# A change to a kernel

A Trainium2 kernel in raw Bass. Each change is traced through the code before it is run; then its result is given, and at the end why.

## The inputs

From the reference program:

~~~python
kernel_name = 'mk_seq_preln_d1_jaxref_r8_61decb'
_drawn_inputs = setup_inputs
def setup_inputs(seed: int=0):
    np.random.seed(seed)
    _w = jnp.asarray
    def _L0_attn_setup():
        import jax, jax.numpy as jnp
        import numpy as np
        import math
        NH, NKV, D = (32, 8, 128)
        def _alibi_slopes(n):
            cp2 = 2 ** math.floor(math.log2(n))
            base = 2.0 ** (-8.0 / cp2)
            slopes = base ** np.arange(1, cp2 + 1, dtype=np.float32)
            if cp2 != n:
                extra_base = 2.0 ** (-4.0 / cp2)
                extra = extra_base ** np.arange(1, 1 + 2 * (n - cp2), 2, dtype=np.float32)
                slopes = np.concatenate([slopes, extra])
            return slopes.astype(np.float32)
        key = jax.random.key(seed)
        k1, k2, k3 = jax.random.split(key, 3)
        B, S, H = (4, 128, 512)
        qkv_out = NH * D + 2 * NKV * D
        return {'hidden_states': jax.random.normal(k1, (B, S, H), jnp.float32) * 0.02, 'w_qkv': jax.random.normal(k2, (H, qkv_out), jnp.float32) * 0.02, 'w_o': jax.random.normal(k3, (NH * D, H), jnp.float32) * 0.02}
    _L0_attn_in = _L0_attn_setup()
    def _L0_ffn_setup():
        import jax, jax.numpy as jnp
        import numpy as np
        IN_F = 512
        OUT_F = 512
        N_CLUSTERS = 64
        THRESHOLD = 0.01
        TEMPERATURE = 0.1
        BATCH, SEQ = (4, 256)
        key = jax.random.key(seed)
        k1, k2, k3, k4, k5 = jax.random.split(key, 5)
        s = 1.0 / np.sqrt(IN_F)
        return {'input': jax.random.normal(k1, (BATCH, SEQ, IN_F), dtype=jnp.float32), 'weight': jax.random.normal(k2, (OUT_F, IN_F), dtype=jnp.float32) * s, 'bias': jax.random.uniform(k3, (OUT_F,), dtype=jnp.float32, minval=-s, maxval=s), 'centroids': jax.random.normal(k4, (N_CLUSTERS, IN_F), dtype=jnp.float32) * s, 'assignments': jax.random.randint(k5, (OUT_F,), 0, N_CLUSTERS, dtype=jnp.int32)}
    _L0_ffn_in = _L0_ffn_setup()
    _d = {'L0_attn_hidden_states': _L0_attn_in['hidden_states'], 'L0_attn_w_qkv': _L0_attn_in['w_qkv'], 'L0_attn_w_o': _L0_attn_in['w_o'], 'L0_ffn_weight': _L0_ffn_in['weight'], 'L0_ffn_bias': _L0_ffn_in['bias'], 'L0_ffn_centroids': _L0_ffn_in['centroids'], 'L0_ffn_assignments': _L0_ffn_in['assignments']}
    _x0 = _d['L0_attn_hidden_states']
    _d['L0_attn_hidden_states'] = jax.random.normal(jax.random.fold_in(jax.random.key(seed), 1), (8, 256, 512), dtype=_x0.dtype)
    del _x0
    return _d
def setup_inputs(seed=0):
    import zlib
    import numpy as np
    out = dict(_drawn_inputs(seed))
    spreads = {}
    factors = {'L0_ffn_bias': 3.354}
    for name, (base, spread) in spreads.items():
        noise = np.random.default_rng([zlib.crc32(name.encode()), seed]).standard_normal(out[name].shape)
        drawn = base * np.exp(spread * noise) if base else spread * noise
        out[name] = jnp.asarray(drawn.astype(out[name].dtype))
    for name, factor in factors.items():
        out[name] = (out[name] * factor).astype(out[name].dtype)
    return out
~~~

## The kernel

This version passes the check below. Parts that the changes do not touch are left out, as marked.

~~~python
from contextlib import ExitStack
import concourse.bass as bass
from concourse import mybir
ALU = mybir.AluOpType
ACT = mybir.ActivationFunctionType
F32 = mybir.dt.float32
F32R = mybir.dt.float32r
BF16 = mybir.dt.bfloat16
I32 = mybir.dt.int32
AX_X = mybir.AxisListType.X
P = 128
BATCH, SEQ, HID = 8, 256, 512
NH, NKV, D = 32, 8, 128
HPG = NH // NKV
TOK = BATCH * SEQ
TILES = TOK // P
NC = HID // P
UT = 512
QUADS = TOK // UT
TPQ = UT // P
UNITS = NKV * QUADS
QKV_W = (HPG + 2) * D
SCALE = float(D) ** -0.5
LN_EPS = 1e-5
MASKED = -3.0e38
BIGGEST = 3.0e38
CLUSTERS = 64
INV_TEMP = 1.0 / 0.10000000149011612
THRESHOLD = 0.01
ALIBI_BASE = 2.0 ** (-8.0 / NH)
PROJ_OUTS = 6
CHUNKS = 6
SCORE_BANKS = 8
PROB_TILES = 6
QTILES = 4
def build(nc, x_in, w_qkv, w_o, w_ffn, b_ffn, cents, assign, out):
    ctx = ExitStack()
    with ctx:
        def sem(name):
            return ctx.enter_context(nc.semaphore(name))
        def sb(name, shape, dt, where=ctx):
            return where.enter_context(nc.sbuf_tensor(name, shape, dt))
        acc = sb("acc", [P, TILES * HID], F32)
        ident = sb("ident", [P, P], F32)
        stats = sb("stats", [P, TPQ, 6], F32)
        meanvar = sb("meanvar", [P, TPQ, 2], F32)
        rs = sb("rs", [P, 6, TPQ], F32)
# ... lines 48 to 58 left out
        wqkv_hi = sb("wqkv_hi", [P, NC, QKV_W], F32R, att)
        wqkv_lo = sb("wqkv_lo", [P, NC, QKV_W], F32R, att)
# ... lines 61 to 68 left out
        prob = sb("prob", [P, PROB_TILES, 512], F32, att)
# ... lines 70 to 79 left out
        x2T_hi, x2T_lo = xnT[:, 0, 0], xnT[:, 0, 1]
        wT_hi, wT_lo = xnT[:, 1, 0], xnT[:, 1, 1]
        cl_exp = dist
        ffn = ExitStack()
        w_raw = sb("w_raw", [P, NC, HID], F32, ffn)
        c_raw = sb("c_raw", [CLUSTERS, HID], F32, ffn)
        sb("gap", [P, 22 * 256], F32, ffn)
        selected = sb("selected", [P, TILES * HID], F32, ffn)
        cT_hi = sb("cT_hi", [P, NC, CLUSTERS], F32R, ffn)
        cT_lo = sb("cT_lo", [P, NC, CLUSTERS], F32R, ffn)
        bias_bc = sb("bias_bc", [P, HID], F32, ffn)
        quad_hits = sb("quad_hits", [P, QUADS * CLUSTERS], BF16, ffn)
        any_hit = sb("any_hit", [P, CLUSTERS], BF16, ffn)
        cluster_sel = sb("cluster_sel", [CLUSTERS, P], BF16, ffn)
        ffn.close()
        ps = ctx.enter_context(nc.psum_tensor("ps", [P, 8, 512], F32))
        PJ = (0, 1)
        TR = (2, 3)
        PV = (4, 5)
        SC = (6, 7)
# ... lines 100 to 111 left out
        wo_ready = sem("wo_ready")
# ... lines 113 to 135 left out
        cl_exp_done = sem("cl_exp_done")
# ... lines 137 to 142 left out
        ffn_step = sem("ffn_step")
        onehot_ready = sem("onehot_ready")
        qk_lo_done = sem("qk_lo_done")
        pT_lo_done = sem("pT_lo_done")
        oT_lo_done = sem("oT_lo_done")
        scores_biased = sem("scores_biased")
# ... lines 149 to 152 left out
        v_lo_done = sem("v_lo_done")
        added = sem("added")
        wT_lo_done = sem("wT_lo_done")
        cl_max_done = sem("cl_max_done")
        hits_done = sem("hits_done")
        dense_out = sem("dense_out")
        any_ready = sem("any_ready")
        csel_ready = sem("csel_ready")
        final = sem("final")
        block = ctx.enter_context(nc.Block())
        WT_BANKS = (SC[0], SC[1], PV[0], PV[1], TR[1])
        def group_count(u):
            return (u + QUADS) >> 2
        def quad_of(u):
            return u % QUADS
        def rows(q, j=0, n=TPQ):
            return bass.ds(q * (TPQ * HID) + j * HID, n * HID)
        def ln_part(quad, part, j):
            if isinstance(quad, int):
                return xnT[:, quad, part, :, j * P:(j + 1) * P]
            flat = xnT[:].rearrange("p q s c t -> p (q s c t)")
            at = quad * (2 * NC * UT) + part * (NC * UT)
            return flat[:, bass.ds(at, NC * UT)].rearrange("p (c t) -> p c t", c=NC)[:, :, j * P:(j + 1) * P]
        LN_AFTER_CHUNK = (0, 2, 2, 3)
        def score_slices(i):
            b, qt, pair = i // 4, i // 2 % 2, i % 2
            heads = (2 * pair, 2 * pair + 1)
            if qt == 0:
                return b, qt, [(h, (h % 2) * SEQ, 3 * b, h * P, 8 * b + h) for h in heads]
            return b, qt, [(h, (h % 2) * SEQ, 3 * b + 1 + pair, (h % 2) * SEQ, 8 * b + HPG + h) for h in heads]
        def chunk_blocks(c):
            b, part = c // 3, c % 3
            if part == 0:
                return b, 0, 0, [(3 * b, h * P) for h in range(HPG)]
            kt = part - 1
            return b, 1, kt, [(3 * b + 1 + h // 2, (h % 2) * SEQ + kt * P) for h in range(HPG)]
        @block.sync
        def _(sp):
            def load_qkv(g, c):
                rows = w_qkv[c * P:(c + 1) * P, :]
                slot = raw[:, c % 2, :]
                done = raw_loaded[c % 2]
                sp.dma_start(slot[:, 0:HPG * D], rows[:, bass.ds(g * (HPG * D), HPG * D)]).then_inc(done, 16)
                sp.dma_start(slot[:, HPG * D:HPG * D + D], rows[:, bass.ds(g * D + NH * D, D)]).then_inc(done, 16)
                sp.dma_start(slot[:, HPG * D + D:QKV_W], rows[:, bass.ds(g * D + (NH + NKV) * D, D)]).then_inc(done, 16)
            def load_o(g, h):
                rows = w_o[bass.ds(g * (HPG * D) + h * D, D), :]
                sp.dma_start(raw[:, h % 2, 0:HID], rows).then_inc(raw_loaded[h % 2], 16)
            def load_group(g, first):
                for n in range(2 * NC):
                    if not (first and n < 2):
                        sp.wait_ge(raw_split, g * (2 * NC) + n - 1)
                    load_qkv(g, n) if n < NC else load_o(g, n - NC)
            load_qkv(0, 0)
            sp.dma_start(acc[:, 0:TPQ * HID].rearrange("p (t d) -> p t d", t=TPQ),
                         x_in[0:UT, :].rearrange("(t p) d -> p t d", p=P)).then_inc(x_loaded[0], 16)
            load_qkv(0, 1)
            for n in range(2, 2 * NC):
                if n == NC:
                    sp.dma_start(prob[0:CLUSTERS, 4, :].bitcast(I32),
                                 assign.rearrange("(a n) -> a n", a=1).broadcast_to([CLUSTERS, HID])).then_inc(assign_loaded, 16)
                    for q in range(1, QUADS):
                        sp.dma_start(acc[:, q * TPQ * HID:(q + 1) * TPQ * HID].rearrange("p (t d) -> p t d", t=TPQ),
                                     x_in[q * UT:(q + 1) * UT, :].rearrange("(t p) d -> p t d", p=P)).then_inc(x_loaded[q], 16)
                sp.wait_ge(raw_split, n - 1)
                load_qkv(0, n) if n < NC else load_o(0, n - NC)
            with sp.Fori(1, NKV) as g:
                load_group(g, False)
            sp.wait_ge(qkv_mm, PROJ_OUTS * (UNITS - QUADS + 1))
            sp.dma_start(w_raw[:], w_ffn.rearrange("(t p) d -> p t d", p=P)).then_inc(wc_loaded, 16)
            sp.dma_start(c_raw[:], cents).then_inc(wc_loaded, 16)
            sp.wait_ge(raw_split, 2 * NC * NKV)
            sp.dma_start(bias_bc[:], b_ffn.rearrange("(a n) -> a n", a=1).broadcast_to([P, HID])).then_inc(bias_loaded, 16)
            for q in range(QUADS):
                sp.wait_ge(final, TPQ * (q + 1))
                sp.dma_start(out[q * UT:(q + 1) * UT, :].rearrange("(t p) d -> p t d", p=P),
                             acc[:, q * TPQ * HID:(q + 1) * TPQ * HID].rearrange("p (t d) -> p t d", t=TPQ)).then_inc(stored, 16)
            sp.wait_ge(stored, 16 * QUADS)
        @block.gpsimd
        def _(pool):
            pool.memset(ident[:], 0.0).then_inc(pool_step, 1)
            pool.memset(ones[:], 1.0).then_inc(ffn_consts, 1)
            pool.iota(cluster_id[:], [[0, 1]], base=0, channel_multiplier=1,
                      allow_small_or_imprecise_dtypes=True).then_inc(ffn_consts, 1)
            pool.iota(dist[:], [[-1, SEQ]], base=P, channel_multiplier=1,
                      allow_small_or_imprecise_dtypes=True).then_inc(pool_step, 1)
            pool.wait_ge(pool_step, 2)
            pool.affine_select(out=ident[:], in_=ident[:], compare_op=ALU.not_equal, fill=1.0, base=0,
                               pattern=[[-1, P]], channel_multiplier=1).then_inc(ident_ready, 1)
            pool.tensor_scalar(dist[:], dist[:], 1.0, None, ALU.max).then_inc(dist_sq, 1)
            def split(slot, width, hi, lo, count, first):
                pool.sem_inc(pool_marks, 1)
                if not first:
                    pool.tensor_scalar(hi, raw[:, slot, 0:width], 1.0, 1.0, ALU.mult, ALU.mult).then_inc(pool_step, 1)
                    pool.wait_ge(pool_step, count)
                return pool.tensor_tensor(lo, raw[:, slot, 0:width], hi.bitcast(F32), ALU.subtract)
            def split_qkv(g):
                for c in range(NC):
                    pool.wait_ge(raw_loaded[c % 2], g * 128 + 48 * (c // 2 + 1))
                    first = isinstance(g, int)
                    if first:
                        pool.wait_ge(w_hi_done, c + 1)
                    i = split(c % 2, QKV_W, wqkv_hi[:, c, :], wqkv_lo[:, c, :], g * (2 * NC) + SETUP + c + 1, first)
                    i.then_inc(raw_split, 1)
                pool.wait_ge(raw_split, g * (2 * NC) + NC)
                pool.sem_inc(wqkv_ready, 1)
            def split_o(g):
                for h in range(HPG):
                    pool.wait_ge(raw_loaded[h % 2], g * 128 + 96 + 16 * (h // 2 + 1))
                    i = split(h % 2, HID, wo_hi[:, h, :], wo_lo[:, h, :], g * (2 * NC) + SETUP + NC + h + 1, False)
                    i.then_inc(raw_split, 1)
                pool.wait_ge(raw_split, g * (2 * NC) + 2 * NC)
                pool.sem_inc(wo_ready, 1)
            SETUP = 2 - NC
            split_qkv(0)
            pool.wait_ge(dist_ready, 1)
            pool.affine_select(out=dist[:], in_=dist[:], compare_op=ALU.not_equal, fill=0.0, base=P,
                               pattern=[[-1, SEQ]], channel_multiplier=1).then_inc(dist_sq, 1)
            pool.wait_ge(dist_sq, 2)
            pool.affine_select(out=dist[:], in_=dist[:], compare_op=ALU.is_ge, fill=MASKED, base=P,
                               pattern=[[-1, SEQ]], channel_multiplier=1).then_inc(dist_sq, 1)
            pool.wait_ge(dist_sq, 3)
            for h in range(HPG):
                i = pool.tensor_scalar(bias[:, h, :], dist[:], ALIBI_BASE ** (h + 1), 1.0, ALU.mult, ALU.mult)
                i.then_inc(dist_sq, 1)
            pool.wait_ge(dist_sq, 3 + HPG)
            pool.sem_inc(bias_ready, 1)
            split_o(0)
            with pool.Fori(1, NKV) as g:
                pool.wait_ge(qkv_mm, g * (PROJ_OUTS * QUADS))
                split_qkv(g)
                pool.wait_ge(scores_biased, g * (SCORE_BANKS * QUADS))
                pool.sem_inc(pool_marks, 1)
                pool.tensor_scalar(bias[:], bias[:], ALIBI_BASE ** HPG, 1.0, ALU.mult, ALU.mult).then_inc(bias_ready, 1)
                pool.wait_ge(wo_mm, g * (4 * QUADS) + 4)
                split_o(g)
        @block.scalar
        def _(act):
# ... lines 291 to 293 left out
            def ln_root(L):
                act.wait_ge(var_ready, L + 1)
                act.activation(rs[:, 1, :], rs[:, 0, :], ACT.Sqrt).then_inc(std_ready, 1)
            def ln_hi(L, j, quad):
                act.wait_ge(ln_mm, L * TPQ + j + 1)
                act.activation(ln_part(quad, 0, j), ps[:, SC[j % 2], :].rearrange("p (c t) -> p c t", c=NC),
                               ACT.Copy).then_inc(ln_hi_done, 1)
            def proj_hi(u, i):
                act.wait_ge(qkv_mm, u * PROJ_OUTS + i + 1)
                src = ps[:, PJ[i % 2], :]
                if i == 0:
                    ins = act.activation(kT[:, :, 0, :], src.rearrange("p (t k) -> p t k", t=TPQ), ACT.Copy)
                elif i == PROJ_OUTS - 1:
                    ins = act.activation(vT[:], src, ACT.Copy)
                else:
                    ins = act.activation(qT_hi[:, i - 1, :], src, ACT.Copy, scale=SCALE)
                ins.then_inc(qkv_hi_done, 1)
            def pT_hi_part(u, c):
                act.wait_ge(pT_mm, u * CHUNKS + c + 1)
                act.activation(pT_hi[:, c % 2, :], ps[:, TR[c % 2], :], ACT.Copy).then_inc(pT_hi_done, 1)
            def oT_hi_part(u, k):
                act.wait_ge(pv_mm, u * QTILES + k + 1)
                act.activation(oT_hi[:, k % 3, :], ps[:, PV[k % 2], :], ACT.Copy).then_inc(oT_hi_done, 1)
            def exps(u, i):
                b, qt, heads = score_slices(i)
                act.wait_ge(scores_biased, u * SCORE_BANKS + i + 1)
                for h, _, tile, col, n in heads:
                    s = prob[:, tile, col:col + (qt + 1) * P]
                    ins = act.activation(s, s, ACT.Exp, bias=negmax[:, n:n + 1], scale=-1.0, accum_out=rowsum[:, n:n + 1])
                ins.then_inc(exp_done, 1)
            def cluster_exps(p):
                act.wait_ge(cl_max_done, p + 1)
                for j in range(TPQ):
                    ins = act.activation(cl_exp[:, j * CLUSTERS:(j + 1) * CLUSTERS],
                                         ps[:, TR[1], j * CLUSTERS:(j + 1) * CLUSTERS], ACT.Exp,
                                         bias=cl_bias[:, j:j + 1], scale=INV_TEMP, accum_out=cl_sum[:, j:j + 1])
                ins.then_inc(cl_exp_done, 1)
            def body(u, proj, attn, L=None, quad=None, p=None):
                for i in range(PROJ_OUTS):
                    if proj:
                        proj_hi(u, i)
                    if attn:
                        pT_hi_part(u, i)
                        if i in (1, 3, 4):
                            oT_hi_part(u, {1: 0, 3: 1, 4: 2}[i])
                    if L is not None:
                        if i == 1:
                            ln_root(L)
                        if i >= 4:
                            ln_hi(L, 2 * i - 8, quad)
                            ln_hi(L, 2 * i - 7, quad)
                if attn:
                    oT_hi_part(u, 3)
                if proj:
                    exps(u, 0)
                    act.wait_ge(v_mm, u + 1)
                    act.activation(v_hi[:], ps[:, TR[0], :].rearrange("p (t d) -> p t d", t=TPQ), ACT.Copy).then_inc(v_hi_done, 1)
                if p is not None:
                    cluster_exps(p)
                if proj:
                    for i in range(1, SCORE_BANKS):
                        exps(u, i)
            def first_w_hi(c):
                act.wait_ge(raw_loaded[c % 2], 48 * (c // 2 + 1))
                act.activation(wqkv_hi[:, c, :], raw[:, c % 2, :], ACT.Copy).then_inc(w_hi_done, 1)
# ... lines 359 to 375 left out
                               ACT.Copy).then_inc(wT_hi_done, 1)
            act.wait_ge(wT_mm, NC + 1)
            act.wait_ge(raw_split, 2 * NC * NKV)
            act.activation(cT_hi[:], ps[:, WT_BANKS[NC], 0:NC * CLUSTERS].rearrange("p (c n) -> p c n", c=NC),
                           ACT.Copy).then_inc(wT_hi_done, 1)
            with act.Fori(UNITS - 2, UNITS) as u:
                body(u, True, True, u - (UNITS - 6), 0, u - (UNITS - 2))
            body(UNITS, False, True, 6, 0, 2)
            ln_root(7)
            for j in range(TPQ):
                ln_hi(7, j, 0)
            cluster_exps(3)
        @block.vector
        def _(dve):
            steps = [0]
            def step(ins):
                steps[0] += 1
                ins.then_inc(dve_step, 1)
                dve.wait_ge(dve_step, steps[0])
            dve.sem_inc(pT_lo_done, CHUNKS)
            dve.sem_inc(oT_lo_done, QTILES)
            dve.sem_inc(added, QTILES)
            LN_STEPS = 8
            def ln_stats(L, quad):
                for j in range(TPQ):
                    ins = dve.bn_stats(stats[:, j, :], acc[:, rows(quad, j, 1)])
                ins.then_inc(ln_step, 1)
                dve.wait_ge(ln_step, L * LN_STEPS + 1)
                dve.sem_inc(dve_marks, 1)
                for j in range(TPQ):
                    ins = dve.bn_aggr(meanvar[:, j, :], stats[:, j, :])
                ins.then_inc(ln_step, 1)
                dve.wait_ge(ln_step, L * LN_STEPS + 2)
                dve.tensor_scalar(rs[:, 0, :], meanvar[:, :, 1], LN_EPS, None, ALU.add).then_inc(var_ready, 1)
            def ln_scale(L):
                n = [2]
                def chained(ins):
                    n[0] += 1
                    ins.then_inc(ln_step, 1)
                    dve.wait_ge(ln_step, L * LN_STEPS + n[0])
                dve.wait_ge(std_ready, L + 1)
                chained(dve.reciprocal(rs[:, 2, :], rs[:, 1, :]))
                chained(dve.tensor_tensor(rs[:, 3, :], rs[:, 2, :], rs[:, 2, :], ALU.mult))
                chained(dve.tensor_tensor(rs[:, 4, :], rs[:, 3, :], rs[:, 0, :], ALU.mult))
                chained(dve.tensor_scalar(rs[:, 3, :], rs[:, 4, :], -0.5, 1.5, ALU.mult, ALU.add))
                chained(dve.tensor_copy(rs[:, 4, :], meanvar[:, :, 0]))
                chained(dve.tensor_tensor(rs[:, 5, :], rs[:, 3, :], rs[:, 2, :], ALU.mult))
                assert n[0] == LN_STEPS
            def ln_apply(L, j, quad, u=None):
                if u is not None:
                    dve.wait_ge(pT_mm, u * CHUNKS + LN_AFTER_CHUNK[j] + 1)
                if not (isinstance(L, int) and L == 0):
                    dve.wait_ge(ln_mm, L * TPQ - TPQ + j + 1)
                dve.tensor_scalar(prob[:, j, :], acc[:, rows(quad, j, 1)], rs[:, 4, j:j + 1], rs[:, 5, j:j + 1],
                                  ALU.subtract, ALU.mult).then_inc(ln_ready, 1)
            def ln_lo(L, j, quad):
                dve.wait_ge(ln_hi_done, L * TPQ + j + 1)
                dve.tensor_tensor(ln_part(quad, 1, j), ps[:, SC[j % 2], :].rearrange("p (c t) -> p c t", c=NC),
                                  ln_part(quad, 0, j).bitcast(F32), ALU.subtract).then_inc(ln_lo_done, 1)
            def proj_lo(u, i):
                dve.wait_ge(qkv_hi_done, u * PROJ_OUTS + i + 1)
# ... lines 437 to 443 left out
                ins.then_inc(qk_lo_done, 1)
            def pT_lo_part(u, c):
                dve.wait_ge(pT_hi_done, u * CHUNKS + c + 1)
                dve.tensor_tensor(pT_lo[:, c % 2, :], ps[:, TR[c % 2], :], pT_hi[:, c % 2, :].bitcast(F32),
                                  ALU.subtract).then_inc(pT_lo_done, 1)
            def oT_lo_part(u, k):
                dve.wait_ge(oT_hi_done, u * QTILES + k + 1)
                dve.tensor_tensor(oT_lo[:, k % 3, :], ps[:, PV[k % 2], :], oT_hi[:, k % 3, :].bitcast(F32),
                                  ALU.subtract).then_inc(oT_lo_done, 1)
            def add_out(u, k):
                dve.wait_ge(wo_mm, u * QTILES + k + 1)
                at = bass.ds(quad_of(u + QUADS - 1) * (TPQ * HID) + k * HID, HID)
                dve.tensor_tensor(acc[:, at], ps[:, PJ[k % 2], :], acc[:, at], ALU.add).then_inc(added, 1)
            def add_bias(u, i):
# ... lines 458 to 468 left out
                for h, bank_col, tile, col, n in heads:
                    s = prob[:, tile, col:col + (qt + 1) * P]
                    ins = dve.tensor_tensor_reduce(
                        out=s, in0=ps[:, SC[i % 2], bank_col:bank_col + (qt + 1) * P], in1=bias[:, h, :] if qt else s,
                        scale=-1.0, scalar=BIGGEST, op0=ALU.add, op1=ALU.min, accum_out=negmax[:, n:n + 1])
                ins.then_inc(scores_biased, 1)
            def normalise(u, i):
                b, qt, heads = score_slices(i)
                first = heads[0][4]
                dve.wait_ge(exp_done, u * SCORE_BANKS + i + 1)
                dve.reciprocal(rinv[:, first:first + 2], rowsum[:, first:first + 2]).then_inc(rinv_done, 1)
                dve.wait_ge(rinv_done, u * SCORE_BANKS + i + 1)
                for h, _, tile, col, n in heads:
                    s = prob[:, tile, col:col + (qt + 1) * P]
                    ins = dve.tensor_scalar(s, s, rinv[:, n:n + 1], None, ALU.mult)
                ins.then_inc(probs_ready, 1)
            FFN_STEPS = 4 + TPQ
            def ffn_wait(p, n):
                dve.wait_ge(ffn_step, p * FFN_STEPS + n)
            def cluster_bias(p):
                dve.wait_ge(logit_mm, p + 1)
                logits = ps[:, TR[1], 0:TPQ * CLUSTERS].rearrange("p (t c) -> p t c", t=TPQ)
                dve.tensor_reduce(cl_nmax[:], logits, AX_X, ALU.max, negate=True).then_inc(ffn_step, 1)
                ffn_wait(p, 1)
                dve.tensor_scalar(cl_bias[:], cl_nmax[:], INV_TEMP, None, ALU.mult).then_inc(cl_max_done, 1)
            def cluster_hits(p):
                dve.wait_ge(cl_exp_done, p + 2)
                dve.reciprocal(cl_rinv[:], cl_sum[:]).then_inc(ffn_step, 1)
                ffn_wait(p, 2)
                for j in range(TPQ):
                    e = cl_exp[:, j * CLUSTERS:(j + 1) * CLUSTERS]
                    ins = dve.tensor_scalar(e, e, cl_rinv[:, j:j + 1], THRESHOLD, ALU.mult, ALU.is_gt)
                ins.then_inc(ffn_step, 1)
                ffn_wait(p, 3)
                dve.tensor_reduce(query_sel[:], cl_exp[:].rearrange("p (t c) -> p t c", t=TPQ), AX_X, ALU.max)
                dve.tensor_reduce(quad_hits[:, bass.ds(p * CLUSTERS, CLUSTERS)],
                                  cl_exp[:].rearrange("p (t c) -> p c t", c=CLUSTERS), AX_X, ALU.max).then_inc(ffn_step, 1)
                ffn_wait(p, 4)
            def dense_part(p, quad, j):
                at = rows(quad, j, 1)
                dve.wait_ge(dense_mm, p * TPQ + j + 1)
                dve.tensor_tensor(selected[:, at], ps[:, PV[j % 2], :], bias_bc[:], ALU.add).then_inc(ffn_step, 1)
                ffn_wait(p, 5 + j)
                dve.scalar_tensor_tensor(selected[:, at], selected[:, at], query_sel[:, j:j + 1], acc[:, at],
                                         ALU.mult, ALU.add).then_inc(dense_out, 1)
            def body(u, proj, attn, L=None, quad=None, source=None, p=None):
                for i in range(PROJ_OUTS):
                    if proj and i < PROJ_OUTS - 1:
# ... lines 517 to 523 left out
                    if L is not None:
                        t_u = u if attn else None
                        if i == 0:
                            if p is not None:
                                dve.wait_ge(added, u * QTILES)
                            ln_stats(L, source)
                        elif i == 1:
# ... lines 531 to 594 left out
            step(dve.tensor_tensor(bias[:, 3, :], bias[:, 2, :], bias[:, 0, :], ALU.add))
            dve.tensor_scalar(dist[:], bias[:, 3, :], -0.5, None, ALU.mult).then_inc(dist_ready, 1)
            dve.wait_ge(x_loaded[1], 16)
            body(0, True, False, 1, 1, 1)
# ... lines 599 to 604 left out
            for t in range(NC):
                dve.wait_ge(wT_hi_done, t + 1)
                dve.tensor_tensor(wT_lo[:, :, t * P:(t + 1) * P], ps[:, WT_BANKS[t], :].rearrange("p (c t) -> p c t", c=NC),
                                  wT_hi[:, :, t * P:(t + 1) * P].bitcast(F32), ALU.subtract).then_inc(wT_lo_done, 1)
            dve.wait_ge(wT_hi_done, NC + 1)
            dve.tensor_tensor(cT_lo[:], ps[:, WT_BANKS[NC], 0:NC * CLUSTERS].rearrange("p (c n) -> p c n", c=NC),
                              cT_hi[:].bitcast(F32), ALU.subtract).then_inc(wT_lo_done, 1)
            dve.wait_ge(bias_loaded, 16)
            with dve.Fori(UNITS - 2, UNITS) as u:
                body(u, True, True, u - (UNITS - 6), 0, u - (UNITS - 2), u - (UNITS - 2))
            body(UNITS, False, True, 6, 0, 2, 2)
            dve.wait_ge(added, QTILES * (UNITS + 1))
            ln_stats(7, 3)
            ln_scale(7)
            for j in range(TPQ):
                ln_apply(7, j, 3)
            for j in range(TPQ):
                ln_lo(7, j, 0)
            cluster_bias(3)
            cluster_hits(3)
            dve.tensor_reduce(any_hit[:], quad_hits[:].rearrange("p (q c) -> p c q", c=CLUSTERS), AX_X, ALU.max).then_inc(any_ready, 1)
            dense_part(3, 3, 0)
            dve.wait_ge(sel_mm, 1)
            dve.tensor_scalar(cluster_sel[:], ps[0:CLUSTERS, PJ[0], 0:P], 0.0, None, ALU.is_gt).then_inc(csel_ready, 1)
            dense_part(3, 3, 1)
            dve.wait_ge(sel_mm, 2)
            def finish(tiles):
                for t in tiles:
                    at = slice(t * HID, (t + 1) * HID)
                    dve.copy_predicated(acc[:, at], ps[:, PJ[1], :].bitcast(I32), selected[:, at]).then_inc(final, 1)
            finish(range(0, 4))
            dense_part(3, 3, 2)
            finish(range(4, 8))
            dense_part(3, 3, 3)
            dve.wait_ge(dense_out, TPQ * (QUADS + 1))
            finish(range(8, TILES))
        @block.tensor
        def _(pe):
            def three_pass(dst, terms, start, stop):
                n = 3 * len(terms)
                m = 0
                for (l_hi, l_lo), (r_hi, r_lo) in terms:
                    for l, r in ((l_hi, r_hi), (l_hi, r_lo), (l_lo, r_hi)):
                        ins = pe.matmul(dst, l, r, start=start and m == 0, stop=stop and m == n - 1)
                        m += 1
                return ins
# ... lines 651 to 654 left out
            def ln_transpose(L, j):
                pe.wait_ge(ln_ready, L * TPQ + j + 1)
                if not (isinstance(L, int) and L == 0 and j < 2):
                    pe.wait_ge(ln_lo_done, L * TPQ + j - 1)
                for c in range(NC):
                    ins = pe.transpose(ps[:, SC[j % 2], c * P:(c + 1) * P], prob[:, j, c * P:(c + 1) * P], ident[:])
                ins.then_inc(ln_mm, 1)
# ... lines 662 to 670 left out
            def transpose_probs(u, c):
                b, qt, kt, blocks = chunk_blocks(c)
                pe.wait_ge(probs_ready, u * SCORE_BANKS - SCORE_BANKS + 4 * b + 2 * qt + 2)
                for h, (bank, col) in enumerate(blocks):
                    ins = pe.transpose(ps[:, TR[c % 2], h * P:(h + 1) * P], prob[:, bank, col:col + P], ident[:])
                ins.then_inc(pT_mm, 1)
            def apply_v(u, c):
                b, qt, kt, _ = chunk_blocks(c)
                k = 2 * b + qt
                pe.wait_ge(pT_lo_done, u * CHUNKS + c + 1)
                if kt == 0:
                    pe.wait_ge(oT_lo_done, u * QTILES + k - 1)
                t = 2 * b + kt
                ins = three_pass(ps[:, PV[k % 2], :], [((v_hi[:, t, :], v_lo[:, t, :]), (pT_hi[:, c % 2, :], pT_lo[:, c % 2, :]))],
                                 kt == 0, kt == qt)
                if kt == qt:
                    ins.then_inc(pv_mm, 1)
            def project_out(u, k):
                pe.wait_ge(oT_lo_done, u * QTILES + k + 1)
                terms = [((oT_hi[:, k % 3, h * P:(h + 1) * P], oT_lo[:, k % 3, h * P:(h + 1) * P]),
                          (wo_hi[:, h, :], wo_lo[:, h, :])) for h in range(HPG)]
                three_pass(ps[:, PJ[k % 2], :], terms, True, True).then_inc(wo_mm, 1)
# ... lines 693 to 708 left out
            def cluster_logits(p, u):
                pe.wait_ge(ln_lo_done, p * TPQ + TPQ * (QUADS + 1))
                pe.wait_ge(cl_exp_done, p + 1)
                if u is not None:
                    pe.wait_ge(pT_lo_done, u * CHUNKS + CHUNKS)
                for j in range(TPQ):
                    at = slice(j * P, (j + 1) * P)
                    terms = [((x2T_hi[:, c, at], x2T_lo[:, c, at]), (cT_hi[:, c, :], cT_lo[:, c, :])) for c in range(NC)]
                    ins = three_pass(ps[:, TR[1], j * CLUSTERS:(j + 1) * CLUSTERS], terms, True, True)
                ins.then_inc(logit_mm, 1)
            def dense(p, j):
                at = slice(j * P, (j + 1) * P)
                pe.wait_ge(dense_out, p * TPQ + j + 3)
                terms = [((x2T_hi[:, c, at], x2T_lo[:, c, at]), (wT_hi[:, c, :], wT_lo[:, c, :])) for c in range(NC)]
                three_pass(ps[:, PV[j % 2], :], terms, True, True).then_inc(dense_mm, 1)
            def body(u, proj, attn, L=None, p=None):
                for i in range(PROJ_OUTS):
                    if proj:
                        if i < 2:
                            if attn:
                                pe.wait_ge(added, u * QTILES + i - 1)
                        else:
                            pe.wait_ge(qk_lo_done, u * 5 + i - 1)
                        project(u, i)
                    if attn:
                        if i == 0:
                            pe.wait_ge(v_lo_done, u)
                        else:
                            pe.wait_ge(pT_lo_done, u * CHUNKS + i - 1)
                        if i == 1 and p is not None:
                            pe.wait_ge(cl_exp_done, p + 1)
                            pe.wait_ge(dense_out, p * TPQ + TPQ)
                        transpose_probs(u, i)
                        if i > 0:
                            apply_v(u, i - 1)
                    if L is not None and i >= 4:
                        if i == 4 and attn:
                            pe.wait_ge(scores_biased, u * SCORE_BANKS)
                        ln_transpose(L, 2 * i - 8)
                        ln_transpose(L, 2 * i - 7)
                if attn:
                    if proj:
                        pe.wait_ge(qk_lo_done, u * 5 + 5)
                    else:
                        pe.wait_ge(added, u * QTILES - 1)
                    pe.wait_ge(wo_ready, group_count(u - 1))
                    project_out(u, 0)
                    apply_v(u, CHUNKS - 1)
# ... lines 757 to 790 left out
                if attn:
                    pe.wait_ge(added, u * QTILES + 2)
                    project_out(u, 3)
                if p is not None:
# ... lines 795 to 802 left out
            with pe.Fori(1, QUADS - 1) as u:
                pe.wait_ge(ln_lo_done, u * TPQ + TPQ)
                body(u, True, True, u + 1)
            pe.wait_ge(ln_lo_done, TPQ * QUADS)
            with pe.Fori(QUADS - 1, UNITS - 2) as u:
                body(u, True, True)
            pe.wait_ge(wc_loaded, 32)
            pe.wait_ge(scores_biased, SCORE_BANKS * (UNITS - 2))
            pe.wait_ge(oT_lo_done, QTILES * (UNITS - 2))
            pe.wait_ge(pT_lo_done, CHUNKS * (UNITS - 2))
            for t in range(NC):
                for c in range(NC):
                    ins = pe.transpose(ps[:, WT_BANKS[t], c * P:(c + 1) * P], w_raw[:, t, c * P:(c + 1) * P], ident[:])
                ins.then_inc(wT_mm, 1)
            for c in range(NC):
                ins = pe.transpose(ps[:, WT_BANKS[NC], c * CLUSTERS:(c + 1) * CLUSTERS], c_raw[:, c * P:(c + 1) * P],
                                   ident[0:CLUSTERS, 0:CLUSTERS])
            ins.then_inc(wT_mm, 1)
            pe.wait_ge(wT_lo_done, NC + 1)
            with pe.Fori(UNITS - 2, UNITS) as u:
                body(u, True, True, u - (UNITS - 6), u - (UNITS - 2))
            body(UNITS, False, True, 6, 2)
            for j in range(TPQ):
                ln_transpose(7, j)
            cluster_logits(3, None)
            dense(3, 0)
            dense(3, 1)
            pe.wait_ge(any_ready, 1)
            pe.matmul(ps[0:CLUSTERS, PJ[0], 0:P], any_hit[:], ones[:], start=True, stop=True).then_inc(sel_mm, 1)
            dense(3, 2)
            pe.wait_ge(csel_ready, 1)
            pe.wait_ge(onehot_ready, 1)
            pe.matmul(ps[:, PJ[1], :], cluster_sel[:], onehot[:], start=True, stop=True).then_inc(sel_mm, 1)
            dense(3, 3)
_INS = ['L0_attn_hidden_states', 'L0_attn_w_qkv', 'L0_attn_w_o', 'L0_ffn_weight', 'L0_ffn_bias', 'L0_ffn_centroids',
        'L0_ffn_assignments']
def kernel(**inputs):
# ... lines 840 to 844 left out
    for name in _INS:
# ... lines 846 to 849 left out
        args.append(nc.dram_tensor(f"in_{name}", a.shape, mybir.dt.from_np(a.dtype), kind="ExternalInput").ap())
    args.append(nc.dram_tensor("out", [TOK, HID], F32, kind="ExternalOutput").ap())
# ... lines 852 to 855 left out
~~~

## The check

Each version is built for the chip and then run in the instruction-level simulator with its race detector on. The run must end, and the outputs must be finite and agree with the reference within bounds. A version can fail by a data race, a semaphore race, a deadlock, NaN or inf, wrong values, a read of memory that it has not written, or a refusal by the build. The simulator fills memory that was never written with NaN and refuses most reads of bytes that still belong to an earlier tile. The race detector takes semaphore waits and drains, with what follows from them, as order. Queue order serves between TensorE's matmuls and transposes, except in the row-tile case below; on another engine it does not order a compute instruction's write after an earlier compute instruction's read, whatever the distance. It also counts as data races, when nothing orders them, two engines on one PSUM bank and 32-partition quadrant, reads included; two matmuls from different row tiles of one tiling mode into one bank and quadrant; and two Pool instructions in which different Q7 cores both read or both write the same 16 partitions, the cores being counted from each operand's start partition. A wait on an engine's compute instruction covers its earlier compute instructions. Most reads of SBUF or PSUM bytes last written under another tensor's name are refused, padding included.

## Change 1, to the kernel above

~~~diff
--- before.py
+++ after.py
@@ -80,13 +80,14 @@
         x2T_hi, x2T_lo = xnT[:, 0, 0], xnT[:, 0, 1]
         wT_hi, wT_lo = xnT[:, 1, 0], xnT[:, 1, 1]
         cl_exp = dist
+        x3T_hi, x3T_lo = wqkv_hi[:, :, 0:UT], wqkv_lo[:, :, 0:UT]
+        LAST = -1
         ffn = ExitStack()
         w_raw = sb("w_raw", [P, NC, HID], F32, ffn)
         c_raw = sb("c_raw", [CLUSTERS, HID], F32, ffn)
         sb("gap", [P, 22 * 256], F32, ffn)
         selected = sb("selected", [P, TILES * HID], F32, ffn)
-        cT_hi = sb("cT_hi", [P, NC, CLUSTERS], F32R, ffn)
-        cT_lo = sb("cT_lo", [P, NC, CLUSTERS], F32R, ffn)
+        cT = sb("cT", [P, NC, 2, CLUSTERS], F32R, ffn)
         bias_bc = sb("bias_bc", [P, HID], F32, ffn)
         quad_hits = sb("quad_hits", [P, QUADS * CLUSTERS], BF16, ffn)
         any_hit = sb("any_hit", [P, CLUSTERS], BF16, ffn)
@@ -160,14 +161,18 @@
         csel_ready = sem("csel_ready")
         final = sem("final")
         block = ctx.enter_context(nc.Block())
-        WT_BANKS = (SC[0], SC[1], PV[0], PV[1], TR[1])
+        WT_BANKS = (PV[0], PV[1], TR[1], SC[0], SC[1])
         def group_count(u):
             return (u + QUADS) >> 2
         def quad_of(u):
             return u % QUADS
         def rows(q, j=0, n=TPQ):
             return bass.ds(q * (TPQ * HID) + j * HID, n * HID)
+        def ffn_x(p):
+            return (x3T_hi, x3T_lo) if isinstance(p, int) and p == QUADS - 1 else (x2T_hi, x2T_lo)
         def ln_part(quad, part, j):
+            if isinstance(quad, int) and quad == LAST:
+                return (x3T_hi, x3T_lo)[part][:, :, j * P:(j + 1) * P]
             if isinstance(quad, int):
                 return xnT[:, quad, part, :, j * P:(j + 1) * P]
             flat = xnT[:].rearrange("p q s c t -> p (q s c t)")
@@ -324,8 +329,8 @@
             def cluster_exps(p):
                 act.wait_ge(cl_max_done, p + 1)
                 for j in range(TPQ):
-                    ins = act.activation(cl_exp[:, j * CLUSTERS:(j + 1) * CLUSTERS],
-                                         ps[:, TR[1], j * CLUSTERS:(j + 1) * CLUSTERS], ACT.Exp,
+                    e = cl_exp[:, j * CLUSTERS:(j + 1) * CLUSTERS]
+                    ins = act.activation(e, e, ACT.Exp,
                                          bias=cl_bias[:, j:j + 1], scale=INV_TEMP, accum_out=cl_sum[:, j:j + 1])
                 ins.then_inc(cl_exp_done, 1)
             def body(u, proj, attn, L=None, quad=None, p=None):
@@ -376,14 +381,28 @@
                                ACT.Copy).then_inc(wT_hi_done, 1)
             act.wait_ge(wT_mm, NC + 1)
             act.wait_ge(raw_split, 2 * NC * NKV)
-            act.activation(cT_hi[:], ps[:, WT_BANKS[NC], 0:NC * CLUSTERS].rearrange("p (c n) -> p c n", c=NC),
+            act.activation(cT[:, :, 0, :], ps[:, WT_BANKS[NC], 0:NC * CLUSTERS].rearrange("p (c n) -> p c n", c=NC),
                            ACT.Copy).then_inc(wT_hi_done, 1)
             with act.Fori(UNITS - 2, UNITS) as u:
                 body(u, True, True, u - (UNITS - 6), 0, u - (UNITS - 2))
-            body(UNITS, False, True, 6, 0, 2)
+            u = UNITS
+            pT_hi_part(u, 0)
+            pT_hi_part(u, 1)
+            oT_hi_part(u, 0)
+            pT_hi_part(u, 2)
+            oT_hi_part(u, 1)
+            ln_root(6)
+            pT_hi_part(u, 3)
+            pT_hi_part(u, 4)
+            oT_hi_part(u, 2)
+            pT_hi_part(u, 5)
+            oT_hi_part(u, 3)
+            for j in range(TPQ):
+                ln_hi(6, j, 0)
+            cluster_exps(2)
             ln_root(7)
             for j in range(TPQ):
-                ln_hi(7, j, 0)
+                ln_hi(7, j, LAST)
             cluster_exps(3)
         @block.vector
         def _(dve):
@@ -395,9 +414,11 @@
             dve.sem_inc(pT_lo_done, CHUNKS)
             dve.sem_inc(oT_lo_done, QTILES)
             dve.sem_inc(added, QTILES)
-            LN_STEPS = 8
-            def ln_stats(L, quad):
+            LN_STEPS = 6
+            def ln_stats(L, quad, one_by_one=None):
                 for j in range(TPQ):
+                    if one_by_one is not None:
+                        dve.wait_ge(*one_by_one(j))
                     ins = dve.bn_stats(stats[:, j, :], acc[:, rows(quad, j, 1)])
                 ins.then_inc(ln_step, 1)
                 dve.wait_ge(ln_step, L * LN_STEPS + 1)
@@ -415,18 +436,16 @@
                     dve.wait_ge(ln_step, L * LN_STEPS + n[0])
                 dve.wait_ge(std_ready, L + 1)
                 chained(dve.reciprocal(rs[:, 2, :], rs[:, 1, :]))
-                chained(dve.tensor_tensor(rs[:, 3, :], rs[:, 2, :], rs[:, 2, :], ALU.mult))
-                chained(dve.tensor_tensor(rs[:, 4, :], rs[:, 3, :], rs[:, 0, :], ALU.mult))
-                chained(dve.tensor_scalar(rs[:, 3, :], rs[:, 4, :], -0.5, 1.5, ALU.mult, ALU.add))
-                chained(dve.tensor_copy(rs[:, 4, :], meanvar[:, :, 0]))
-                chained(dve.tensor_tensor(rs[:, 5, :], rs[:, 3, :], rs[:, 2, :], ALU.mult))
+                chained(dve.tensor_tensor(rs[:, 3, :], rs[:, 2, :], rs[:, 0, :], ALU.mult))
+                chained(dve.scalar_tensor_tensor(rs[:, 4, :], rs[:, 3, :], -0.5, rs[:, 2, :], ALU.mult, ALU.mult))
+                chained(dve.scalar_tensor_tensor(rs[:, 5, :], rs[:, 4, :], 1.5, rs[:, 2, :], ALU.add, ALU.mult))
                 assert n[0] == LN_STEPS
             def ln_apply(L, j, quad, u=None):
                 if u is not None:
                     dve.wait_ge(pT_mm, u * CHUNKS + LN_AFTER_CHUNK[j] + 1)
                 if not (isinstance(L, int) and L == 0):
                     dve.wait_ge(ln_mm, L * TPQ - TPQ + j + 1)
-                dve.tensor_scalar(prob[:, j, :], acc[:, rows(quad, j, 1)], rs[:, 4, j:j + 1], rs[:, 5, j:j + 1],
+                dve.tensor_scalar(prob[:, j, :], acc[:, rows(quad, j, 1)], meanvar[:, j, 0:1], rs[:, 5, j:j + 1],
                                   ALU.subtract, ALU.mult).then_inc(ln_ready, 1)
             def ln_lo(L, j, quad):
                 dve.wait_ge(ln_hi_done, L * TPQ + j + 1)
@@ -482,33 +501,38 @@
                     s = prob[:, tile, col:col + (qt + 1) * P]
                     ins = dve.tensor_scalar(s, s, rinv[:, n:n + 1], None, ALU.mult)
                 ins.then_inc(probs_ready, 1)
-            FFN_STEPS = 4 + TPQ
+            FFN_STEPS = 6 + TPQ
             def ffn_wait(p, n):
                 dve.wait_ge(ffn_step, p * FFN_STEPS + n)
             def cluster_bias(p):
                 dve.wait_ge(logit_mm, p + 1)
-                logits = ps[:, TR[1], 0:TPQ * CLUSTERS].rearrange("p (t c) -> p t c", t=TPQ)
+                halves = ps[:, TR[1], :].rearrange("p (t s c) -> p t s c", t=TPQ, s=2)
+                logits = cl_exp[:].rearrange("p (t c) -> p t c", t=TPQ)
+                dve.tensor_copy(logits, halves[:, :, 1, :]).then_inc(ffn_step, 1)
+                ffn_wait(p, 1)
+                dve.tensor_tensor(logits, halves[:, :, 0, :], logits, ALU.add).then_inc(ffn_step, 1)
+                ffn_wait(p, 2)
                 dve.tensor_reduce(cl_nmax[:], logits, AX_X, ALU.max, negate=True).then_inc(ffn_step, 1)
-                ffn_wait(p, 1)
+                ffn_wait(p, 3)
                 dve.tensor_scalar(cl_bias[:], cl_nmax[:], INV_TEMP, None, ALU.mult).then_inc(cl_max_done, 1)
             def cluster_hits(p):
                 dve.wait_ge(cl_exp_done, p + 2)
                 dve.reciprocal(cl_rinv[:], cl_sum[:]).then_inc(ffn_step, 1)
-                ffn_wait(p, 2)
+                ffn_wait(p, 4)
                 for j in range(TPQ):
                     e = cl_exp[:, j * CLUSTERS:(j + 1) * CLUSTERS]
                     ins = dve.tensor_scalar(e, e, cl_rinv[:, j:j + 1], THRESHOLD, ALU.mult, ALU.is_gt)
                 ins.then_inc(ffn_step, 1)
-                ffn_wait(p, 3)
+                ffn_wait(p, 5)
                 dve.tensor_reduce(query_sel[:], cl_exp[:].rearrange("p (t c) -> p t c", t=TPQ), AX_X, ALU.max)
                 dve.tensor_reduce(quad_hits[:, bass.ds(p * CLUSTERS, CLUSTERS)],
                                   cl_exp[:].rearrange("p (t c) -> p c t", c=CLUSTERS), AX_X, ALU.max).then_inc(ffn_step, 1)
-                ffn_wait(p, 4)
+                ffn_wait(p, 6)
             def dense_part(p, quad, j):
                 at = rows(quad, j, 1)
                 dve.wait_ge(dense_mm, p * TPQ + j + 1)
                 dve.tensor_tensor(selected[:, at], ps[:, PV[j % 2], :], bias_bc[:], ALU.add).then_inc(ffn_step, 1)
-                ffn_wait(p, 5 + j)
+                ffn_wait(p, 7 + j)
                 dve.scalar_tensor_tensor(selected[:, at], selected[:, at], query_sel[:, j:j + 1], acc[:, at],
                                          ALU.mult, ALU.add).then_inc(dense_out, 1)
             def body(u, proj, attn, L=None, quad=None, source=None, p=None):
@@ -607,20 +631,56 @@
                 dve.tensor_tensor(wT_lo[:, :, t * P:(t + 1) * P], ps[:, WT_BANKS[t], :].rearrange("p (c t) -> p c t", c=NC),
                                   wT_hi[:, :, t * P:(t + 1) * P].bitcast(F32), ALU.subtract).then_inc(wT_lo_done, 1)
             dve.wait_ge(wT_hi_done, NC + 1)
-            dve.tensor_tensor(cT_lo[:], ps[:, WT_BANKS[NC], 0:NC * CLUSTERS].rearrange("p (c n) -> p c n", c=NC),
-                              cT_hi[:].bitcast(F32), ALU.subtract).then_inc(wT_lo_done, 1)
+            dve.tensor_tensor(cT[:, :, 1, :], ps[:, WT_BANKS[NC], 0:NC * CLUSTERS].rearrange("p (c n) -> p c n", c=NC),
+                              cT[:, :, 0, :].bitcast(F32), ALU.subtract).then_inc(wT_lo_done, 1)
             dve.wait_ge(bias_loaded, 16)
             with dve.Fori(UNITS - 2, UNITS) as u:
                 body(u, True, True, u - (UNITS - 6), 0, u - (UNITS - 2), u - (UNITS - 2))
-            body(UNITS, False, True, 6, 0, 2, 2)
-            dve.wait_ge(added, QTILES * (UNITS + 1))
-            ln_stats(7, 3)
+            u = UNITS
+            def finish(tiles):
+                for t in tiles:
+                    at = slice(t * HID, (t + 1) * HID)
+                    dve.copy_predicated(acc[:, at], ps[:, PJ[1], :].bitcast(I32), selected[:, at]).then_inc(final, 1)
+            pT_lo_part(u, 0)
+            pT_lo_part(u, 1)
+            oT_lo_part(u, 0)
+            pT_lo_part(u, 2)
+            oT_lo_part(u, 1)
+            normalise(u - 1, 4)
+            normalise(u - 1, 5)
+            normalise(u - 1, 6)
+            normalise(u - 1, 7)
+            dve.wait_ge(added, u * QTILES)
+            ln_stats(6, 2)
+            pT_lo_part(u, 3)
+            pT_lo_part(u, 4)
+            ln_scale(6)
+            oT_lo_part(u, 2)
+            pT_lo_part(u, 5)
+            ln_apply(6, 0, 2, u)
+            ln_apply(6, 1, 2, u)
+            oT_lo_part(u, 3)
+            add_out(u, 0)
+            add_out(u, 1)
+            ln_apply(6, 2, 2, u)
+            ln_apply(6, 3, 2, u)
+            for j in range(TPQ):
+                ln_lo(6, j, 0)
+            add_out(u, 2)
+            add_out(u, 3)
+            ln_stats(7, 3, lambda j: (added, u * QTILES + j + 1))
+            cluster_bias(2)
             ln_scale(7)
             for j in range(TPQ):
                 ln_apply(7, j, 3)
+            cluster_hits(2)
+            dense_part(2, 2, 0)
             for j in range(TPQ):
-                ln_lo(7, j, 0)
+                ln_lo(7, j, LAST)
+            dense_part(2, 2, 1)
+            dense_part(2, 2, 2)
             cluster_bias(3)
+            dense_part(2, 2, 3)
             cluster_hits(3)
             dve.tensor_reduce(any_hit[:], quad_hits[:].rearrange("p (q c) -> p c q", c=CLUSTERS), AX_X, ALU.max).then_inc(any_ready, 1)
             dense_part(3, 3, 0)
@@ -628,10 +688,6 @@
             dve.tensor_scalar(cluster_sel[:], ps[0:CLUSTERS, PJ[0], 0:P], 0.0, None, ALU.is_gt).then_inc(csel_ready, 1)
             dense_part(3, 3, 1)
             dve.wait_ge(sel_mm, 2)
-            def finish(tiles):
-                for t in tiles:
-                    at = slice(t * HID, (t + 1) * HID)
-                    dve.copy_predicated(acc[:, at], ps[:, PJ[1], :].bitcast(I32), selected[:, at]).then_inc(final, 1)
             finish(range(0, 4))
             dense_part(3, 3, 2)
             finish(range(4, 8))
@@ -712,14 +768,16 @@
                 if u is not None:
                     pe.wait_ge(pT_lo_done, u * CHUNKS + CHUNKS)
                 for j in range(TPQ):
-                    at = slice(j * P, (j + 1) * P)
-                    terms = [((x2T_hi[:, c, at], x2T_lo[:, c, at]), (cT_hi[:, c, :], cT_lo[:, c, :])) for c in range(NC)]
-                    ins = three_pass(ps[:, TR[1], j * CLUSTERS:(j + 1) * CLUSTERS], terms, True, True)
+                    for c in range(NC):
+                        for n, x in enumerate(ffn_x(p)):
+                            ins = pe.matmul(ps[:, TR[1], j * P:(j + 1) * P], x[:, c, j * P:(j + 1) * P], cT[:, c, :, :],
+                                            start=c == n == 0, stop=c == NC - 1 and n == 1)
                 ins.then_inc(logit_mm, 1)
             def dense(p, j):
                 at = slice(j * P, (j + 1) * P)
                 pe.wait_ge(dense_out, p * TPQ + j + 3)
-                terms = [((x2T_hi[:, c, at], x2T_lo[:, c, at]), (wT_hi[:, c, :], wT_lo[:, c, :])) for c in range(NC)]
+                x_hi, x_lo = ffn_x(p)
+                terms = [((x_hi[:, c, at], x_lo[:, c, at]), (wT_hi[:, c, :], wT_lo[:, c, :])) for c in range(NC)]
                 three_pass(ps[:, PV[j % 2], :], terms, True, True).then_inc(dense_mm, 1)
             def body(u, proj, attn, L=None, p=None):
                 for i in range(PROJ_OUTS):
@@ -736,6 +794,7 @@
                         else:
                             pe.wait_ge(pT_lo_done, u * CHUNKS + i - 1)
                         if i == 1 and p is not None:
+                            pe.wait_ge(wT_lo_done, NC + 1)
                             pe.wait_ge(cl_exp_done, p + 1)
                             pe.wait_ge(dense_out, p * TPQ + TPQ)
                         transpose_probs(u, i)
@@ -807,10 +866,11 @@
             with pe.Fori(QUADS - 1, UNITS - 2) as u:
                 body(u, True, True)
             pe.wait_ge(wc_loaded, 32)
-            pe.wait_ge(scores_biased, SCORE_BANKS * (UNITS - 2))
             pe.wait_ge(oT_lo_done, QTILES * (UNITS - 2))
             pe.wait_ge(pT_lo_done, CHUNKS * (UNITS - 2))
             for t in range(NC):
+                if t == NC - 1:
+                    pe.wait_ge(scores_biased, SCORE_BANKS * (UNITS - 2))
                 for c in range(NC):
                     ins = pe.transpose(ps[:, WT_BANKS[t], c * P:(c + 1) * P], w_raw[:, t, c * P:(c + 1) * P], ident[:])
                 ins.then_inc(wT_mm, 1)
@@ -818,13 +878,50 @@
                 ins = pe.transpose(ps[:, WT_BANKS[NC], c * CLUSTERS:(c + 1) * CLUSTERS], c_raw[:, c * P:(c + 1) * P],
                                    ident[0:CLUSTERS, 0:CLUSTERS])
             ins.then_inc(wT_mm, 1)
-            pe.wait_ge(wT_lo_done, NC + 1)
             with pe.Fori(UNITS - 2, UNITS) as u:
                 body(u, True, True, u - (UNITS - 6), u - (UNITS - 2))
-            body(UNITS, False, True, 6, 2)
+            u = UNITS
+            pe.wait_ge(v_lo_done, u)
+            transpose_probs(u, 0)
+            pe.wait_ge(cl_exp_done, 3)
+            transpose_probs(u, 1)
+            pe.wait_ge(dense_out, TPQ * 3)
+            apply_v(u, 0)
+            pe.wait_ge(pT_lo_done, u * CHUNKS + 1)
+            transpose_probs(u, 2)
+            apply_v(u, 1)
+            apply_v(u, 2)
+            pe.wait_ge(pT_lo_done, u * CHUNKS + 2)
+            pe.wait_ge(added, u * QTILES)
+            pe.wait_ge(wo_ready, group_count(u - 1))
+            project_out(u, 0)
+            transpose_probs(u, 3)
+            project_out(u, 1)
+            pe.wait_ge(pT_lo_done, u * CHUNKS + 3)
+            transpose_probs(u, 4)
+            apply_v(u, 3)
+            pe.wait_ge(pT_lo_done, u * CHUNKS + 4)
+            transpose_probs(u, 5)
+            apply_v(u, 4)
+            apply_v(u, 5)
+            pe.wait_ge(scores_biased, u * SCORE_BANKS)
+            ln_transpose(6, 0)
+            ln_transpose(6, 1)
+            pe.wait_ge(added, u * QTILES + 1)
+            project_out(u, 2)
+            ln_transpose(6, 2)
+            ln_transpose(6, 3)
+            pe.wait_ge(added, u * QTILES + 2)
+            project_out(u, 3)
+            cluster_logits(2, u)
+            pe.wait_ge(oT_lo_done, u * QTILES + QTILES)
+            dense(2, 0)
+            dense(2, 1)
             for j in range(TPQ):
                 ln_transpose(7, j)
+            dense(2, 2)
             cluster_logits(3, None)
+            dense(2, 3)
             dense(3, 0)
             dense(3, 1)
             pe.wait_ge(any_ready, 1)
~~~

### Trace

1. The diff, hunk by hunk.
   - Aliases: `x3T_hi/lo` over `wqkv_hi/lo[:, :, 0:UT]`; `cT_hi` and `cT_lo` merge into `cT [P, NC, 2, 64]`.
   - `WT_BANKS` becomes (4, 5, 3, 6, 7); `ffn_x` and the `LAST` branch of `ln_part` are added.
   - `cluster_exps` reads `cl_exp` in SBUF, not bank 3.
   - The scalar tail of unit 32 is unrolled, and `ln_hi(7, j, LAST)` writes x3T.
   - `LN_STEPS` goes 8 to 6 with a shorter Newton chain, and `ln_apply` reads `meanvar`.
   - `FFN_STEPS` goes 8 to 10; `cluster_bias` gains two steps.
   - The vector tail is unrolled and reordered; `finish` moves up.
   - The tensor side: logits become four products in 128 columns per tile, `dense` uses `ffn_x`, the `wT_lo_done` wait moves into `body`, the `scores_biased` wait moves to t = 3, and the tail is unrolled.

2. Space. `cT` is 4*2*64*4 = 2048 bytes, the sum of the two old tensors, so later `ffn` addresses stay put.

3. x3T. Does `ln_hi(7, j, LAST)` overwrite weights still being read or written? It waits `ln_mm` of 28+j+1, an increment that follows every `project(31, i)` on TensorE, and that wait covers earlier TensorE work. Pool's last `wqkv` write precedes `raw_split` 64, for which ScalarE waited before writing `cT`. The lo half follows through `ln_hi_done`. The bytes keep the names `wqkv_hi` and `wqkv_lo`. Closed by those waits.

4. Transposed-weight banks. For t = 0, 1, 2 the banks are 4, 5, 3, covered by `oT_lo_done` 120 and `pT_lo_done` 180. For t = 3 and the centroids the banks are 6 and 7, behind `scores_biased` 240. After the removed wait, trip i = 0 of unit 30 runs a projection into bank 0 and `transpose_probs(u, 0)` into bank 2; neither is in `WT_BANKS`. At i = 1 `wT_lo_done` NC+1 is waited for before bank 3 is touched, and banks 4 to 7 come later. `project` is left out, but `proj_hi` reads banks PJ. Nothing is exposed.

5. LayerNorm chain. With y = 1/std: rs3 = y*var, rs4 = (rs3*-0.5)*y, rs5 = (rs4+1.5)*y, the same Newton step. Steps: stats 1, aggr 2, chained 3 to 6, so `n[0] == 6` holds. Could `bn_aggr` for L = 7 overwrite `meanvar` under `ln_apply(6, j)`? `ln_lo(6, j)` waits `ln_hi_done`, which follows `ln_mm`, which follows `ln_ready` of that apply. Ordered.

6. Logits. `start=c == n == 0` is true only for c = 0, n = 0. Each tile's group closes before the next opens, so clearing bank 3's bits harms no open group. Columns j*128..j*128+63 hold x times c_hi, the next 64 x times c_lo; `halves` has shape [P, 4, 2, 64] to match. The add takes one PSUM and one SBUF input, within VectorE's limit of a single PSUM tensor input. `cl_exp` is `dist`, 256 columns, last read by Pool before `raw_split` 64, and `bias_loaded` carries that order to VectorE.

7. ScalarE and TensorE in the unit-32 tail. `added` starts at 4 and is 4u = 128 at the start, so `project_out(u, 0)` and `(u, 1)` pass at 128, `(u, 2)` at 129, `(u, 3)` at 130. VectorE issues `add_out(u, 0)` and `(u, 1)` before needing later outputs. `ln_transpose(6, 2)` needs `ln_lo_done` 25, from `ln_lo(6, 0)`, which needs only transpose 0. `ln_stats(7)` waits 129 to 132, reached by the four `add_out`. No cycle appears here.

8. `ffn_step`, per p with base 10p. `cluster_bias` increments three times and waits n = 1, 2, 3; `cluster_hits` three times, waiting n = 4, 5, 6; the dense parts once each, waiting 7+j. Ten in all, equal to `FFN_STEPS`, provided all ten of one p come before the first of the next. Is that order kept in the rewritten tail?

9. Units 30 and 31. The vector `body` is partly left out, so its placement of the parts is unseen. Still, TensorE's tail waits `dense_out` TPQ*3 = 12, and the closing `dense_wait` target TPQ*(QUADS+1) = 20 against 16 parts gives a starting 4; so all eight parts of p = 0 and 1 are done before the tail's dense work. `ffn_step` is then 20.

10. Correction to step 9: the closing line is `dve.wait_ge(dense_out, TPQ * (QUADS + 1))`; the arithmetic stands.

11. The tail by hand.
   - `cluster_bias(2)`: 21, 22, 23, waits 21, 22, 23.
   - `cluster_hits(2)`: 24, 25, 26, waits equal.
   - `dense_part(2, 2, 0)`: 27. `dense_part(2, 2, 1)`: 28. `dense_part(2, 2, 2)`: 29, wait 20+9 = 29.
   - `cluster_bias(3)`: waits `logit_mm` 4, met by `cluster_logits(3, None)`, which needs `ln_lo_done` 32 and `cl_exp_done` 4, both available. Its `tensor_copy` raises `ffn_step` to 30. Then `ffn_wait(3, 1)` asks for 3*10+1 = 31.
   The missing increment is that of `dense_part(2, 2, 3)`, on the next line of the same VectorE stream. Nothing printed on another engine increments `ffn_step`.

12. Could an unseen extra increment rescue it? An offset of one in the left-out vector lines would leave every earlier `ffn_wait` one short of its own producer, in the passing version too: `ffn_wait(0, 1)` would pass before the reduction feeding `cl_bias` landed. The old tail called all four parts of p = 2 (inside `body`) before `cluster_bias(3)`, so the base matched exactly there. The old code fits a start of zero.

13. What stands still: VectorE waits for 31 with 30. TensorE runs `dense(2, 3)` (`dense_out` 14 is there), then `dense(3, 0)` at 15 passes after three parts, then `dense(3, 1)` asks for 16 and stops. ScalarE's `cluster_exps(3)` waits `cl_max_done` 4, and SP waits `final` 4. None can release VectorE.

14. Weighing. Races, PSUM banks, aliases and arithmetic up to that point close on the printed lines. The step count is certain on every schedule: `cluster_bias(3)` placed before the last dense part of p = 2 waits one above what can be reached. The forecast is a hang in the tail before any output is stored.

Verdict before the run: it deadlocks (chance of passing: 4 in 100).

### Result

The version deadlocked.

~~~text
DeadlockException: Deadlock detected!
simulate(): machine quiescent with 60 timeline(s) still parked — deadlock:
  core 0 I-204: parked on SemWait { wait: SyncWait { sync_type: semaphore, id: 165, ant_name: Some("final"), wait_mode: sem_ge_imm, wait_value: Some(4), wait_reg: None }, receive_overhead_ns: 0 }
  core 0 I-2228: parked on SemWait { wait: SyncWait { sync_type: semaphore, id: 147, ant_name: Some("ffn_step"), wait_mode: sem_ge_imm, wait_value: Some(31), wait_reg: None }, receive_overhead_ns: 7 }
  core 0 I-4120: parked on SemWait { wait: SyncWait { sync_type: semaphore, id: 162, ant_name: Some("dense_out"), wait_mode: sem_ge_imm, wait_value: Some(16), wait_reg: None }, receive_overhead_ns: 29 }
[cut]
~~~

## Trying a fix

Step 11 found this fault: VectorE (I-2228) waits for `ffn_step` 31 with 30 reached, the missing increment being that of `dense_part(2, 2, 3)` behind it. Step 13 places `dense_out` 16 (TensorE) and `final` 4 (SP). That part must precede `cluster_bias(3)`.

~~~diff
--- before.py
+++ after.py
@@ -680,6 +680,6 @@
             dense_part(2, 2, 1)
             dense_part(2, 2, 2)
+            dense_part(2, 2, 3)
             cluster_bias(3)
-            dense_part(2, 2, 3)
             cluster_hits(3)
             dve.tensor_reduce(any_hit[:], quad_hits[:].rearrange("p (q c) -> p c q", c=CLUSTERS), AX_X, ALU.max).then_inc(any_ready, 1)
~~~

`dense_part(2, 2, 3)` raises `ffn_step` to 30 and `cluster_bias(3)` then reaches 31. The part needs `dense_mm` 12 from `dense(2, 3)`, which needs `dense_out` 14, reached after part 1, and sits behind `cluster_logits(3, None)`, whose waits are met earlier. The old `query_sel` is read before `cluster_hits(3)`, ordered through `cl_max_done` and `cl_exp_done`. The remaining risk is a race or wrong values in the tail that the hang hid. Chance of passing: 90 in 100.

The patched version passed the check.

The run confirms that the tail completes without races and with right values; the patched version was not run on a chip. The patch cures the fault: every `ffn_step` wait again names its own producer. It gives up one part of the reordering: `cluster_bias(3)`, and with it ScalarE's `cluster_exps(3)`, must now follow both `dense(2, 3)` and the part that reads it. The try's sentence that the part must precede `cluster_bias(3)` holds only while the wait targets stay as they are. The order of change 1 could also be kept with new targets: 30, 31 and 32 for the three waits of `cluster_bias(3)`, and 33 for the wait of `dense_part(2, 2, 3)`; the later targets stay. That version was not run.

## Why change 1 failed

The rule comes from the code: `p * FFN_STEPS + n` with `FFN_STEPS = 6 + TPQ` holds only if every step of one p precedes the first step of the next. Before the change, `body(UNITS, False, True, 6, 0, 2, 2)` finished the parts of p = 2 before `cluster_bias(3)` began.

A chip would hang too (not run): no engine can supply the increment, and the Trainium skill's page on debugging hangs lists unsatisfiable semaphore waits as a cause.

The trace in hindsight. The forecast of a hang was right. Step 11 decided it by recounting `ffn_step` in the new issue order. The stops that step 13 gives for VectorE, TensorE and SP match the printed part of the message; the one for ScalarE is not among its printed lines. Step 9 misnamed a line and step 10 corrected it. Steps 9 and 12 rested partly on the left-out lines of `body` for the start of 20; the parked wait alone gives only its target, but the stop itself and the pass after one moved call agree with that start. The passes given to x3T, the transposed-weight banks, `meanvar` and the 128-column logits are supported by the patched version, which keeps those lines.

To carry over. When calls that share one step counter with fixed per-round offsets are reordered so that one round's steps fall after the next round has begun, recount the semaphore at each wait in the new issue order.
